# A change to a kernel

A Trainium2 kernel in raw Bass. Each change is traced through the code before it is run; then its result is given, and at the end why.

## The inputs

The reference program's inputs, by name, type and shape:

~~~text
L0_attn_a_x: float32 [8, 512, 256]
L0_attn_a_Wq: float32 [256, 1024]
L0_attn_a_Wk: float32 [256, 2048]
L0_attn_a_Wv: float32 [256, 2048]
L0_attn_a_Wb: float32 [256, 16]
L0_attn_a_Wa: float32 [256, 8]
L0_attn_a_A_log: float32 [8]
L0_attn_a_dt_bias: float32 [8]
L0_attn_a_conv_q_w: float32 [1024, 1, 4]
L0_attn_a_conv_k_w: float32 [2048, 1, 4]
L0_attn_a_conv_v_w: float32 [2048, 1, 4]
L0_attn_a_Wg: float32 [256, 1024]
L0_attn_a_norm_w: float32 [128]
L0_attn_a_Wo: float32 [1024, 256]
L0_attn_b_Wq: float32 [256, 2048]
L0_attn_b_Wk: float32 [256, 512]
L0_attn_b_Wv: float32 [256, 512]
L0_attn_b_Wg: float32 [2048, 4]
L0_attn_b_Wd: float32 [512, 4]
L0_attn_b_Wo: float32 [2048, 256]
L0_ffn_W1: float32 [512, 256]
L0_ffn_b1: float32 [512]
L0_ffn_W2: float32 [512, 512]
L0_ffn_b2: float32 [512]
L0_ffn_W3: float32 [256, 512]
L0_ffn_b3: float32 [256]
~~~

## The kernel

This version passes the check below. Parts that the changes do not touch are left out, as marked.

~~~python
from contextlib import ExitStack
import numpy as np
import concourse.bass as bass
from concourse import mybir
ACT = mybir.ActivationFunctionType
ALU = mybir.AluOpType
F32 = mybir.dt.float32
F32R = mybir.dt.float32r
AX_X = mybir.AxisListType.X
P = 128
B, L, D = 8, 512, 256
KD = D // P
TT = L // P
H = 8
NJ = 2
C = 64
# ... lines 17 to 25 left out
LEVELS = (4, 5, 6)
SM = 1 << LEVELS[0]
NSM = NC * P // SM
CONSTS = {}
_at = 0
for _name, _width in (("ident", P), ("ones", P), ("le_rep", P), ("gt_rep", P), ("pick0", P), ("pick1", P),
                      ("le", C), ("gt", C), ("reach", C), ("levels", len(LEVELS) * C), ("causal", P),
                      ("tails", TT * (TT - 1)), ("tail_count", TT), ("pick_group", HKV * P),
                      ("below", SM * SM), ("unit", SM * SM), ("first", SM)):
# ... lines 35 to 37 left out
def constants():
# ... lines 39 to 53 left out
    lev = np.zeros((P, len(LEVELS), C), np.float32)
    lev[:, -1, :] = -1.0
    for i, l in enumerate(LEVELS[:-1]):
        s = 1 << l
        for at in range(0, P, 2 * s):
            lev[at:at + s, i, 0:s] = -1.0
    put("levels", lev.reshape(P, len(LEVELS) * C))
    put("first", r[:, None] % (2 * SM) == np.arange(SM)[None, :])
    put("below", np.tile(-np.tril(np.ones((SM, SM)), -1).reshape(1, -1), (P, 1)))
    put("unit", np.tile(np.eye(SM).reshape(1, -1), (P, 1)))
# ... lines 64 to 70 left out
class Chain:
    def __init__(self, eng, sem):
        self.eng, self.sem, self.n, self.base = eng, sem, 0, 0
    def link(self, ins):
        self.n += 1
        ins.then_inc(self.sem, 1)
        self.eng.wait_ge(self.sem, self.base + self.n)
    def mark(self, ins):
        self.n += 1
        ins.then_inc(self.sem, 1)
# ... lines 81 to 83 left out
def build_tables(nc, io, sems):
    BH = B * H
    with ExitStack() as ctx:
        def sb(name, shape, dtype=F32):
            return ctx.enter_context(nc.sbuf_tensor(name, shape, dtype))
# ... lines 89 to 218 left out
        def _(act):
# ... lines 220 to 222 left out
            def root(b):
                act.wait_ge(s["t_mv"], b + 1)
                nc.scalar.activation(rstd[:], mv[:, :, 1], ACT.Sqrt, bias=eps[:]).then_inc(s["t_std"], 1)
# ... lines 226 to 249 left out
            nc.scalar.activation(a_exp[:], a_abs[:], ACT.Exp, scale=-1.0).then_inc(s["t_exp"], 1)
# ... lines 251 to 259 left out
        def _(dve):
# ... lines 261 to 274 left out
            def normed(b, par):
# ... lines 276 to 278 left out
                for m in range(TT):
                    ins = V.tensor_scalar(xn[:, m, :], x[par][:, m, :], mv[:, m, 0:1], rstd[:, m:m + 1], ALU.subtract, ALU.mult)
                ins.then_inc(s["t_xn"], 1)
# ... lines 282 to 302 left out
            ch.link(V.tensor_tensor(by_batch(a_in[:]), columns(NJ * H), per_head(heads[:, 0:H]), ALU.add))
            V.scalar_tensor_tensor(out=a_abs[:], in0=a_in[:], scalar=-1.0, in1=a_in[:], op0=ALU.mult, op1=ALU.max).then_inc(s["t_abs"], 1)
            dve.wait_ge(s["t_exp"], 1)
            ch.link(V.tensor_scalar(a_den[:], a_exp[:], 2.0, None, ALU.add))
# ... lines 307 to 309 left out
            ch.link(V.tensor_scalar(poly[:], z2[:], 2.0 / 17, 2.0 / 15, ALU.mult, ALU.add))
            for n in (13, 11, 9, 7, 5, 3, 1):
                ch.link(V.tensor_tensor(poly[:], poly[:], z2[:], ALU.mult))
                ch.link(V.tensor_scalar(poly[:], poly[:], 2.0 / n, None, ALU.add))
            ch.link(V.tensor_tensor(poly[:], poly[:], z[:], ALU.mult))
            ch.link(V.scalar_tensor_tensor(out=poly[:], in0=a_in[:], scalar=0.0, in1=poly[:], op0=ALU.max, op1=ALU.add))
# ... lines 316 to 328 left out
def delta_rule(nc, io, sems):
    with ExitStack() as ctx:
        def sb(name, shape, dtype=F32):
            return ctx.enter_context(nc.sbuf_tensor(name, shape, dtype))
# ... lines 333 to 336 left out
        HC = NC // 2
        QN = 4
# ... lines 339 to 347 left out
        ctab = some(QN, "g_ctab", [P, 2, NC])
        conv = some(2, "g_conv", [P, L])
        kT = some(QN, "g_kT", [P, L, NJ])
# ... lines 351 to 354 left out
        ss, rk2, rk, bk2, bk = (sb(f"g_{n}", [P, NC]) for n in ("ss", "rk2", "rk", "bk2", "bk"))
        ssq, floor = sb("g_ssq", [P, TT]), sb("g_floor", [P, TT])
        qden = some(QN, "g_qden", [P, TT])
        kend = some(QN, "g_kend", [P, NC, P])
        bv = some(2, "g_bv", [P, NC, P])
        U = some(2, "g_U", [P, NC, P])
        T = sb("g_T", [P, NC, P])
        Lm = some(2, "g_L", [P, NC, P])
        nu0, nu1 = sb("g_nu0", [P, NC, 2 * SM]), sb("g_nu1", [P, NC, 2 * SM])
        last = sb("g_last", [P, 2, HC, C])
        dm = sb("g_dm", [P, NC, C])
        dmt = some(2, "g_dmt", [P, NC, C])
        gam = some(2, "g_gam", [P, L])
        rep = sb("g_rep", [P, 3, P], F32R)
        gsum = sb("g_gsum", [P, 2, NC, C], F32R)
        at = some(QN, "g_at", [P, NC, P])
        qg = some(2, "g_qg", [P, NC, P])
        gate = some(QN, "g_gate", [P, L])
        S = some(2, "g_S", [P, P])
# ... lines 374 to 380 stand in the diff
        prod = sb("g_prod", [NSM, SM, SM])
        inv = sb("g_inv", [NSM, 2, SM, SM])
        scrap = sb("g_scrap", [P, 32])
        tiny = sb("g_tiny", [P, 1])
        lev = ps("g_lev", [P, 2, HC, P])
        r = [ps(f"g_r{i}", [P, L]) for i in range(4)]
        chn = ps("g_chn", [P, TT, P])
        ob = ps("g_ob", [P, TT, P])
        s = sems
        UNITS = B * H
        gate_b = lev[:, 1].rearrange("p c n -> p (c n)")
        BANK = {K0: r[0][:], K1: r[1][:], V0: r[2][:], QB: r[3][:], V1: r[2][:], GB: gate_b}
        TURN = {K0: 0, K1: 1, V0: 2, QB: 3, V1: 4}
        PROJ = {K0: 0, K1: 1, V0: 2, GB: 3, QB: 4, V1: 5}
# ... lines 395 to 397 left out
        def by_chunk(bank, n=P):
# ... lines 399 to 403 left out
        QUAD = [slice(i, i + 2 * SM) for i in range(0, P, 2 * SM)]
# ... lines 405 to 413 left out
        def blocks_of(name):
            ap = io[name]
            return bass.AP(tensor=ap.tensor, offset=ap.offset, ap=[[SM * P + SM, NSM], [P, SM], [1, SM]])
        NLV = len(LEVELS)
        START = {"d_proj": 1, "d_conv": 1, "d_silu": 2, "d_gate": 2, "d_store": 1, "d_kend": 2, "d_qg": 2, "d_at": 1, "d_on": 1,
                 "d_oT": 1, "d_U": 1, "d_L": 2, "d_bv": 2, "d_qsq": 1, "d_o": 2, "d_TU": 1, "d_zero": 1}
        block = ctx.enter_context(nc.Block())
        def units(eng, turn):
            with eng.Fori(0, B // 2) as i:
                for j in (0, 1):
                    b = i * 2 + j
                    for hp in range(H // QN):
                        for q in range(QN):
                            turn(b * H + hp * QN + q, q, b * (H // 2) + hp * (QN // 2) + q // 2, b, hp, j)
        @block.sync
        def _(sp):
            sp.dma_start(const[:], io["consts"]).then_inc(s["d_const"], 16)
            sp.dma_start(norm_w[:], io["norm_w"]).then_inc(s["d_const"], 16)
            def store(u):
                sp.wait_ge(s["d_oT"], u + 1)
# ... lines 434 to 444 left out
            def turn(u, q, pair, b, hp, j):
# ... lines 446 to 448 left out
                tap_rows(hp * QN + q + 1, 1 - par)
# ... lines 450 to 453 left out
                if hp * QN + q == 0:
# ... lines 455 to 457 left out
                weights(hp * QN + q + 2)
# ... lines 459 to 463 left out
                sp.wait_ge(s["d_un"], NLV * u + NLV - 1)
                sp.wait_ge(s["d_XT"], 32 * u + 32)
                rows_T = chunks_of("low_d").rearrange("p (c e) n -> p e c n", e=2)
                sp.dma_start(parity(T)[:, 0], rows_T[:, 0]).then_inc(s["d_TU"], 16)
                for to, of in ((slice(0, C), slice(C, P)), (slice(C, P), slice(0, C))):
                    sp.dma_start(parity(T)[to, 1], rows_T[of, 1]).then_inc(s["d_TU"], 16)
                sp.wait_ge(s["d_u"], NC * u + NC)
# ... lines 471 to 495 left out
        def _(pe):
            M = nc.tensor
            ident = cc["ident"]
            def project(u, par, n, j, pieces=(0, 1)):
                terms = [(a[par], c[j], k) for k in range(KD) for a, c in ((w_hi, x_hi), (w_hi, x_lo), (w_lo, x_hi))]
                for i, (a, c, k) in enumerate(terms):
                    if k not in pieces:
                        continue
                    mm = M.matmul(BANK[n], a[:, k, n, :], c[:, k, :], start=(i == 0), stop=(i == len(terms) - 1))
                if KD - 1 in pieces:
                    mm.then_inc(s["d_proj"], 1)
            def transposes(bank, src, n, sem, ready=None):
                dst = by_chunk(bank)
                for c in range(n):
                    if ready and c == n - 1:
                        ready()
                    mm = M.transpose(dst[:, c, :], src(c), ident)
# ... lines 513 to 516 left out
                    pe.wait_ge(s["d_L"], 2 * u + 4)
            def have_mask(u, li):
                pe.wait_ge(s["d_nus"], 2 * u + li + 1)
            def have_copy(u, li):
                pe.wait_ge(s["d_Tc"], 2 * u + li + 1)
            def have_U(u, li):
                pe.wait_ge(s["d_U"], NLV * u + li + 2)
            def nu_small(u, o):
                for p in range(HC):
                    for c in (2 * p, 2 * p + 1):
                        for i, at_ in enumerate(QUAD):
                            mm = M.matmul(lev[QUAD[home(i, c)], c % 2, p, 0:SM], Lm[o][at_, c, at_], U[o][at_, c, at_.start + SM:at_.stop], start=True, stop=True)
                mm.then_inc(s["d_nu"], 1)
            def un_small(u):
                for p in range(HC):
# ... lines 532 to 545 stand in the diff
                        for i in (0, 2):
                            a, d = QUAD[i], QUAD[i + 1]
                            mm = M.matmul(lev[QUAD[home(i, c)], c % 2, p, 4 * SM:6 * SM], Lm[o][d, c, a], U[o][d, c, d], start=True, stop=True)
                mm.then_inc(s["d_nu"], 1)
            def un_mid(u):
                for p in range(HC):
                    for c in (2 * p, 2 * p + 1):
                        for i in (0, 2):
                            a, h = QUAD[i], QUAD[home(i, c)]
                            mm = M.matmul(lev[a, c % 2, p, 6 * SM:8 * SM], T[h, c, a], nu1[h, c, :], start=True, stop=True)
                mm.then_inc(s["d_un"], 1)
            def nu_last(u, o):
                for p in range(HC):
                    for e in (0, 1):
                        c, h = 2 * p + e, slice(e * C, (e + 1) * C)
                        M.matmul(lev[h, 0, p, 0:C], U[o][0:C, c, 0:C], ident[0:C, 0:C], start=True, stop=True)
                        mm = M.matmul(lev[h, 1, p, C:P], Lm[o][C:P, c, 0:C], U[o][C:P, c, C:P], start=True, stop=True)
                mm.then_inc(s["d_nu"], 1)
            def un_last(u):
                for p in range(HC):
                    for e in (0, 1):
                        h = slice(e * C, (e + 1) * C)
                        mm = M.matmul(lev[0:C, e, p, 0:C], last[h, 0, p, :], last[h, 1, p, :], start=True, stop=True)
                mm.then_inc(s["d_un"], 1)
            def spread_end(u):
                pe.wait_ge(s["d_gm"], u + 1)
                M.matmul(dm_b[:], rep[:, 1, :], gsum[:, 1], start=True, stop=True).then_inc(s["d_dm"], 1)
            def spread_read(u):
                M.matmul(dmt_b[:], rep[:, 2, :], gsum[:, 0], start=True, stop=True).then_inc(s["d_dm"], 1)
            def spread_start(u):
                pe.wait_ge(s["d_exp"], 3 * u + 1)
                M.matmul(gam_b[:], rep[:, 0, :], gsum[:, 0], start=True, stop=True).then_inc(s["d_dm"], 1)
            def chain_ks(u, q, c):
                pe.wait_ge(s["d_S"], (NC - 1) * u + c)
                keys = kT[(q + 2) % QN][:].rearrange("p (c t) j -> p c (t j)", c=NC)
                M.matmul(chn[:, 0, :], keys[:, c, :], S[c % 2][:], start=True, stop=True).then_inc(s["d_ks"], 1)
            def chain_u(u, par, c):
                if c == 0:
                    pe.wait_ge(s["d_U"], NLV * u + 1)
                else:
                    pe.wait_ge(s["d_R"], (NC - 1) * u + c)
                M.matmul(chn[:, 1, :], U[par][:, c, :], bv[par][:, 0, :] if c == 0 else R[:], start=True, stop=True).then_inc(s["d_u"], 1)
            def chain_s(u, q, c, made, ready=None):
                if c == 0:
                    pe.wait_ge(s["d_kend"], 2 * made - 1)
                    pe.wait_ge(s["d_at"], made)
                pe.wait_ge(s["d_us"], NC * u + c + 1)
                if c < NC - 1:
                    M.matmul(chn[:, 2, :], kend[(q + 2) % QN][:, c, :], us[:], start=True, stop=True).then_inc(s["d_ds"], 1)
                dst = ob[:, c // 2, :]
                if c == 0:
                    pe.wait_ge(s["d_qg"], u + 1)
                    pe.wait_ge(s["d_oT"], u + 1)
                mm = M.matmul(dst, at[(q + 2) % QN][:, c, :], us[:], start=(c % 2 == 0), stop=False)
                if ready is not None:
                    ready()
                if c:
                    mm = M.matmul(dst, qg[q % 2][:, c, :], S[c % 2][:], start=False, stop=(c % 2 == 1))
                if c == NC - 1:
                    mm.then_inc(s["d_o"], 1)
            def turn(u, q, pair, b, hp, j, own=True, inverse=True):
                par = q % 2
                o = 1 - par
                jn = 1 - j if own and hp * QN + q == H - 1 else j
                made = u + 1 if inverse else u
                keys = lambda x: x[:].rearrange("p (c t) j -> p c (t j)", c=NC)
                def gram(e):
                    for p in range(HC):
                        k = keys(kT[q])[:, 2 * p + e, :]
                        mm = M.matmul(lev[:, e, p, :], k, k, start=True, stop=True)
                    mm.then_inc(s["d_gram"], 1)
                def read_out(hf):
                    dst = by_chunk(kq_b, C)
                    for c in range(hf * HC, (hf + 1) * HC):
                        mm = M.matmul(dst[:, c, :], keys(kT[q])[:, c, :], qT[:, c * C:(c + 1) * C], start=True, stop=True)
                    return mm
                if own or inverse:
# ... lines 623 to 658 left out
                if own:
                    pe.wait_ge(s["d_silu"], 5 * u + 6)
                    pe.wait_ge(s["d_kend"], 2 * u + 3)
                    pe.wait_ge(s["d_ksq"], 2 * u + 1)
                    read_out(0)
                chain_u(u, par, 4)
                if own:
                    read_out(1).then_inc(s["d_kq"], 1)
                chain_s(u, q, 4, made, (lambda: have_inverse(u, own)) if inverse else None)
                if inverse:
                    nu_small(u, o)
                chain_ks(u, q, 5)
                if own:
                    pe.wait_ge(s["d_kend"], 2 * u + 4)
                    pe.wait_ge(s["d_ksq"], 2 * u + 2)
                    transposes(qtr_b, lambda m: qT[:, m * P:(m + 1) * P], TT, s["d_qtr"])
                if inverse:
                    have_mask(u, 0)
                chain_u(u, par, 5)
                if inverse:
                    un_small(u)
                chain_s(u, q, 5, made)
                if own:
                    pe.wait_ge(s["d_conv"], 5 * u + 6)
                    spread_end(u + 1)
                    spread_read(u + 1)
                chain_ks(u, q, 6)
                if own:
                    if hp * QN + q == H - 1:
                        pe.wait_ge(s["d_x"], 32 * b + 64)
                    pe.wait_ge(s["d_wlo"], u + 2)
                    pe.wait_ge(s["d_at"], u + 2)
# ... lines 691 to 706 stand in the diff
                chain_u(u, par, 7)
                if own:
                    pe.wait_ge(s["d_silu"], 5 * u + 7)
                    pe.wait_ge(s["d_exp"], 3 * u + 5)
                    transposes(vtr_b[0], lambda c: keys(vT)[:, c, :], HC, s["d_vtr"])
                    pe.wait_ge(s["d_exp"], 3 * u + 6)
                    transposes(vtr_b[1], lambda c: keys(vT)[:, HC + c, :], HC, s["d_vtr"])
                chain_s(u, q, 7, made, (lambda: have_U(u, 1)) if inverse else None)
                if inverse:
                    nu_last(u, o)
                if own:
                    pe.wait_ge(s["d_qsq"], u + 2)
                    project(u + 1, 1 - par, K1, jn, (0,))
                if inverse:
                    have_copy(u, 1)
                if own:
                    project(u + 1, 1 - par, K1, jn, (1,))
                if inverse:
# ... lines 725 to 728 left out
                pe.wait_ge(s["d_on"], u + 2)
                for m in range(TT):
                    mm = M.transpose(ob[:, m, :], on[:, m, :], ident)
                mm.then_inc(s["d_ot"], 1)
                if inverse:
# ... lines 734 to 751 left out
            turn(UNITS + 1, 1, None, None, None, 0, own=False, inverse=False)
        @block.scalar
        def _(act):
            A = nc.scalar.activation
            def silu(u, q, n):
                act.wait_ge(s["d_conv"], 5 * u + TURN[n] + 2)
                dst = {K0: kT[q][:, :, 0], K1: kT[q][:, :, 1], V0: vT[:, :, 0], V1: vT[:, :, 1], QB: qT[:]}[n]
                if n == K0:
                    act.wait_ge(s["d_o"], u + 1)
                A(dst, conv[TURN[n] % 2][:], ACT.Silu).then_inc(s["d_silu"], 1)
            def first_tap(u, par, n):
                act.wait_ge(s["d_silu"], 5 * u + TURN[n] + 1)
                act.wait_ge(s["d_proj"], NB * u + 1 + PROJ[n] + 1)
                A(conv[TURN[n] % 2][:], BANK[n], ACT.Copy, scale=taps[par][:, n, CONV - 1:CONV]).then_inc(s["d_tap"], 1)
            def copy_u(u, c):
                act.wait_ge(s["d_u"], NC * u + c + 1)
                A(us[:], chn[:, 1, :], ACT.Copy).then_inc(s["d_us"], 1)
            def mask_small(u):
                act.wait_ge(s["d_nu"], NLV * u + 1)
                A(parity(nu0)[:, :, :, SM:2 * SM], lev[:, :, :, 0:SM], ACT.Copy, scale=levels[:, 0, 0:1]).then_inc(s["d_nus"], 1)
            def mask_mid(u):
# ... lines 773 to 779 stand in the diff
                    ins = A(dst, lev[QUAD[q], 0, :, 2 * SM:4 * SM].rearrange("p c (e n) -> p c e n", e=2), ACT.Copy)
                ins.then_inc(s["d_Tc"], 1)
            def copy_last(u):
                act.wait_ge(s["d_nu"], NLV * u + 3)
                ap = lev[:, 0, :, 0:C]
                both = bass.AP(tensor=ap.tensor, offset=ap.offset, ap=[list(ap.ap[0]), [HC * P + C, 2], [P, HC], [1, C]])
                A(last[:], both, ACT.Copy, scale=-1.0).then_inc(s["d_Tc"], 1)
            def decay_end(u):
                act.wait_ge(s["d_dm"], 3 * u + 1)
                A(dm[:].rearrange("p c n -> p (c n)"), dm_b[:], ACT.Exp).then_inc(s["d_exp"], 1)
            def decay_read(u, par):
                act.wait_ge(s["d_dm"], 3 * u + 2)
                A(dmt[par][:].rearrange("p c n -> p (c n)"), dmt_b[:], ACT.Exp).then_inc(s["d_exp"], 1)
            def decay_start(u, par):
                act.wait_ge(s["d_dm"], 3 * u + 3)
                A(gam[par][:], gam_b[:], ACT.Exp).then_inc(s["d_exp"], 1)
            def squares(u, hf):
                act.wait_ge(s["d_ktr"], 2 * u + 1 + hf)
                for c in range(hf * HC, (hf + 1) * HC):
                    ins = A(sq[:, c, :], by_chunk(ktr_b[hf])[:, c - hf * HC, :], ACT.Square, accum_out=ss[:, c:c + 1])
                ins.then_inc(s["d_ksq"], 1)
            def turn(u, q, pair=None, b=None, hp=None, j=None, own=True, inverse=True):
                par = q % 2
                copy_u(u, 0)
                if own:
                    A(tiny[:], tiny[:], ACT.Silu)
                    silu(u, q, K0)
                copy_u(u, 1)
                if own:
                    first_tap(u, par, V0)
                    act.wait_ge(s["d_proj"], NB * u + 1 + PROJ[GB] + 1)
                    act.wait_ge(s["d_oT"], u + 1)
                    A(gate[q][:], gate_b, ACT.Silu).then_inc(s["d_gate"], 1)
# ... lines 813 to 818 left out
                    silu(u, q, V0)
                copy_u(u, 3)
                if own:
                    act.wait_ge(s["d_qg"], u + 2)
                    silu(u, q, QB)
                    first_tap(u, par, V1)
                copy_u(u, 4)
                if inverse:
                    mask_small(u)
                if own:
                    silu(u, q, V1)
                copy_u(u, 5)
                if own:
                    act.wait_ge(s["d_qtr"], u + 1)
# ... lines 833 to 840 stand in the diff
                copy_u(u, 6)
                if own:
# ... lines 843 to 848 stand in the diff
                    first_tap(u + 1, 1 - par, K0)
                copy_u(u, 7)
                if own:
                    act.wait_ge(s["d_rk2"], u + 1)
                    A(rk[:], rk2[:], ACT.Sqrt).then_inc(s["d_rk"], 1)
                if inverse:
                    copy_last(u)
                act.wait_ge(s["d_o"], u + 3)
# ... lines 857 to 864 stand in the diff
            A(w_hi[0][:], w_raw[:], ACT.Copy).then_inc(s["d_whi"], 1)
            act.wait_ge(s["d_zero"], 1)
            decay_end(0)
            decay_read(0, 0)
            decay_start(0, 0)
            act.wait_ge(s["d_w0"], 16)
            first_tap(0, 0, K0)
            first_tap(0, 0, K1)
            units(act, turn)
            turn(UNITS, 0, own=False)
            turn(UNITS + 1, 1, own=False, inverse=False)
        @block.vector
        def _(dve):
            V = nc.vector
            ch = Chain(dve, s["d_dve"])
            PER, PRE, AFTER = 13, 3, 2
            LAST = 1
            def convolve(u, par, n, first, last):
                y, x = conv[TURN[n] % 2], BANK[n]
                for k in range(first, last):
# ... lines 885 to 889 left out
                    ins = V.scalar_tensor_tensor(out=y[:, k:L], in0=x[:, 0:L - k], scalar=tap, in1=y[:, k:L], op0=ALU.mult, op1=ALU.add)
                    if k < CONV - 1:
                        conv_link[0] = ch.mark(ins)
                    else:
                        ins.then_inc(s["d_conv"], 1)
            conv_link = [0]
            def add_small(u, o, quads):
                for i in quads:
                    to = parity(U[o])[QUAD[i], :, :, QUAD[i].start + SM:QUAD[i].stop]
                    ins = V.tensor_tensor(to, to, lev[QUAD[i], :, :, SM:2 * SM], ALU.add)
                return ins
            def add_mid(u, o):
                dve.wait_ge(s["d_un"], NLV * u + 2)
                for i in (0, 2):
                    to = parity(U[o])[QUAD[i], :, :, QUAD[i + 1]]
                    ins = V.tensor_tensor(to, to, lev[QUAD[i], :, :, 6 * SM:8 * SM], ALU.add)
                ins.then_inc(s["d_U"], 1)
            def add_last(u, o):
                dve.wait_ge(s["d_un"], NLV * u + 3)
                to = parity(U[o])[0:C, :, :, C:P]
                V.tensor_tensor(to, to, lev[0:C, :, :, 0:C], ALU.subtract).then_inc(s["d_U"], 1)
            def chain_R(u, q, c):
                dve.wait_ge(s["d_ks"], (NC - 1) * u + c)
                V.scalar_tensor_tensor(out=R[:], in0=chn[:, 0, :], scalar=ctab[(q + 2) % QN][:, 0, c:c + 1], in1=bv[q % 2][:, c, :],
                                       op0=ALU.mult, op1=ALU.add).then_inc(s["d_R"], 1)
            def chain_S(u, q, c):
                dve.wait_ge(s["d_ds"], (NC - 1) * u + c + 1)
                if c == 0:
                    ins = V.tensor_copy(S[1][:], chn[:, 2, :])
                else:
                    ins = V.scalar_tensor_tensor(out=S[(c + 1) % 2][:], in0=S[c % 2][:], scalar=ctab[(q + 2) % QN][:, 1, c:c + 1], in1=chn[:, 2, :],
                                                 op0=ALU.mult, op1=ALU.add)
                ins.then_inc(s["d_S"], 1)
            def lower(u, par, hf):
# ... lines 924 to 926 left out
                V.tensor_tensor(parity(Lm[par])[:, hf].rearrange("p c (t j) -> p c t j", j=NJ), lev[:, hf].rearrange("p c (t j) -> p c t j", j=NJ),
                                parity(dm)[:, hf].unsqueeze(3).to_broadcast([P, HC, C, NJ]), ALU.mult).then_inc(s["d_L"], 1)
            def end_keys(u, q, hf):
                V.tensor_tensor(half(kend[q], hf), by_chunk(ktr_b[hf]), tab[q % 2][:, 3, hf * HC:(hf + 1) * HC].unsqueeze(2).to_broadcast([P, HC, P]),
                                ALU.mult).then_inc(s["d_kend"], 1)
            def turn(u, q, pair=None, b=None, hp=None, j=None, own=True, inverse=True, base=None):
# ... lines 933 to 942 left out
                chain_S(u, q, 0)
# ... lines 944 to 948 left out
                chain_S(u, q, 1)
# ... lines 950 to 954 left out
                chain_S(u, q, 2)
# ... lines 956 to 965 left out
                    end_keys(u, q, 0)
                chain_S(u, q, 3)
                if own:
                    lower(u, par, 0)
                chain_R(u, q, 4)
                if own:
                    lower(u, par, 1)
                    convolve(u, par, V1, 1, 3)
                chain_S(u, q, 4)
                if own:
                    end_keys(u, q, 1)
                    convolve(u, par, V1, 3, 4)
                chain_R(u, q, 5)
                if own:
                    dve.wait_ge(s["d_kq"], u + 1)
                    dve.wait_ge(s["d_dp"], 2 * u + 1)
                    V.tensor_tensor(own_half(at[q]), pairs(by_chunk(kq_b, C)), pairs(dmt[par][:]), ALU.mult).then_inc(s["d_at"], 1)
                if inverse:
                    dve.wait_ge(s["d_un"], NLV * u + 1)
# ... lines 985 to 991 stand in the diff
                if own:
                    dve.wait_ge(s["d_qsq"], u + 2)
                    V.scalar_tensor_tensor(out=qden[q][:], in0=ssq[:], scalar=NORM_GUARD, in1=floor[:], op0=ALU.max, op1=ALU.mult)
                chain_R(u, q, 7)
                if inverse:
                    add_mid(u, o)
                if own:
                    dve.wait_ge(s[f"d_w{1 - par}"], 16 * (pair + par) + 16)
                    convolve(u + 1, 1 - par, K0, 1, 2)
                    dve.wait_ge(s["d_rk"], u + 1)
# ... lines 1002 to 1009 stand in the diff
                if inverse:
                    add_last(u, o)
                dve.wait_ge(s["d_ot"], u + 1)
                dve.wait_ge(s["d_store"], 16 * u + 17)
                V.scalar_tensor_tensor(out=oT[:], in0=ob[:].rearrange("p m n -> p (m n)"), scalar=norm_w[:], in1=gate[(q + 2) % QN][:],
                                       op0=ALU.mult, op1=ALU.mult).then_inc(s["d_oT"], 1)
                if own and PER != ch.n:
                    raise ValueError(f"links of one turn: {ch.n}")
            for t in (oT, *kT, *kend, *bv, *U):
                V.memset(t[:], 0.0)
            V.memset(scrap[:, 31:32], 0.0).then_inc(s["d_zero2"], 1)
            dve.wait_ge(s["d_zero"], 1)
            dve.wait_ge(s["d_const"], 32)
            V.tensor_copy(nu0[:, :, 0:SM], cc["first"].unsqueeze(1).to_broadcast([P, NC, SM]))
# ... lines 1024 to 1032 left out
            turn(UNITS + 1, 1, own=False, inverse=False, base=UNITS * PER + PRE + LAST)
        @block.gpsimd
        def _(pool):
            G = nc.gpsimd
            ch = Chain(pool, s["d_sub"])
            STEPS = 2 * (SM - 2) + 2
# ... lines 1039 to 1051 left out
            def substitute(u):
                pool.wait_ge(s["d_D"], 16 * u + 16)
                for k in range(1, SM - 1):
                    shape = [NSM, SM - 1 - k, k]
                    rest = small[:, k + 1:SM, 0:k]
                    ch.link(G.tensor_tensor(prod[:, 0:SM - 1 - k, 0:k], small[:, k + 1:SM, k:k + 1].to_broadcast(shape),
                                            small[:, k:k + 1, 0:k].to_broadcast(shape), ALU.mult))
                    ch.link(G.tensor_tensor(rest, rest, prod[:, 0:SM - 1 - k, 0:k], ALU.subtract))
                block_of = lambda name: cc[name][0:NSM].rearrange("p (i j) -> p i j", j=SM)
                ch.link(G.tensor_tensor(prod[:], small[:], block_of("below"), ALU.mult))
                G.tensor_tensor(inv[:, 0], prod[:], block_of("unit"), ALU.add)
                G.tensor_tensor(inv[:, 1], prod[:].rearrange("p i j -> p j i"), block_of("unit"), ALU.add).then_inc(s["d_X"], 1)
            def turn(u, q, pair, b, hp, j):
# ... lines 1065 to 1079 left out
                pool.wait_ge(s["d_o"], u + 3)
                span = lambda t: t[:].rearrange("p (i e n) -> p i e n", e=2, n=C)
                G.tensor_tensor(own_half(qg[par]), span(qT), span(gam[par]), ALU.mult).then_inc(s["d_qg"], 1)
                assert ch.n == STEPS
            for t in (tiny, T, *Lm, *at, *qg, *gate, *ctab):
                G.memset(t[:], 0.0)
            for t in qden:
                G.memset(t[:], 1.0)
            pool.wait_ge(s["d_whi"], 1)
            G.tensor_tensor(w_lo[0][:], w_raw[:], w_hi[0][:], ALU.subtract).then_inc(s["d_wlo"], 1)
            pool.wait_ge(s["d_zero2"], 1)
            at_col = 0
            for name, count in START.items():
                for _ in range(count):
                    G.memset(scrap[:, at_col:at_col + 1], 0.0).then_inc(s[name], 1)
                    at_col += 1
            pool.wait_ge(s["d_zero"], 1)
            pool.wait_ge(s["d_const"], 32)
            sums(0, 0, 0)
            units(pool, turn)
# ... lines 1100 to 1107 stand in the diff
            return ctx.enter_context(nc.sbuf_tensor(f"{p}_{name}", shape, dtype))
        def ps(name, shape):
            return ctx.enter_context(nc.psum_tensor(f"{p}_{name}", shape, F32))
        def parts(name, shape):
            return tuple(sb(f"{name}_{i}", shape, F32R) for i in ("hi", "lo"))
        s = {n: sems[f"{p}_{n}"] for n in FFN_SEMS}
        ident = sb("ident", [P, P])
        F1, F2 = io["w1T"].shape[1], io["w2T"].shape[1]
        N1, N2 = F1 // P, F2 // P
        raw_a = sb("raw_a", [P, max(N1 * F2, H * D)])
        raw_1, raw_3 = sb("raw_1", [P, KD * F1]), sb("raw_3", [P, N2 * D])
        w1, w2, w3 = parts("w1", [P, KD, F1]), parts("w2", [P, N1, F2]), parts("w3", [P, N2, D])
        b1, b2, b3 = sb("b1", [P, N1]), sb("b2", [P, N2]), sb("b3", [P, D])
        wo = parts("wo", [P, H, D]) if delta_out else None
# ... lines 1122 to 1150 left out
        def _(sp):
# ... lines 1152 to 1168 left out
            sp.dma_start(b1[:], io["b1"]).then_inc(s["bias"], 16)
            sp.dma_start(b2[:], io["b2"]).then_inc(s["bias"], 16)
            sp.dma_start(b3[:], io["b3"].partition_broadcast(P)).then_inc(s["bias"], 16)
# ... lines 1172 to 1194 left out
        def _(pe):
            M = nc.tensor
            def product(out, terms):
                n = 0
                for hi, lo, moving_hi, moving_lo in terms:
                    for a, c in ((hi, moving_hi), (lo, moving_hi), (hi, moving_lo)):
                        mm = M.matmul(out, a, c, start=(n == 0), stop=(n == 3 * len(terms) - 1))
# ... lines 1202 to 1212 left out
            def turn_rows(b):
                pe.wait_ge(s["xn"], b + 1)
                for k in range(KD):
                    for m in range(TT):
                        mm = M.transpose(xps[k][:, m * P:(m + 1) * P], xn[:, m, k * P:(k + 1) * P], ident[:])
# ... lines 1218 to 1261 left out
        def _(act):
            A = nc.scalar.activation
            def norm(b):
                act.wait_ge(s["mv"], b + 1)
                A(rstd[:], mv[:, :, 1], ACT.Sqrt, bias=eps[:]).then_inc(s["std"], 1)
            def columns(b):
                for k in range(KD):
                    act.wait_ge(s["tr"], KD * b + k + 1)
                    A(x_hi[:, k, :], xps[k][:], ACT.Copy).then_inc(s["x_hi"], 1)
            def heads(b, hs_):
                for h in hs_:
                    A(o_hi[:, h, :], oT[:, h, :], ACT.Copy).then_inc(s["o_hi"], 1)
            def relu(b, n, bias, done, free, first, sem):
# ... lines 1275 to 1277 left out
                A(hs[:, n, :], hid[n][:], ACT.Relu, bias=bias[:, n:n + 1]).then_inc(s[sem], 1)
            def high(b, n, hi, have, sem):
                act.wait_ge(s[have], 4 * b + n + 1)
                A(hi[:, n, :], hs[:, n, :], ACT.Copy).then_inc(s[sem], 1)
# ... lines 1282 to 1308 left out
            def split(i):
                pair, raw, name = weights[i]
                act.wait_ge(s[name], 16)
                A(flat(pair[0]), raw[:, 0:pair[0].shape[1] * pair[0].shape[2]], ACT.Copy).then_inc(s["w_hi"], 1)
# ... lines 1313 to 1324 left out
            act.wait_ge(s["bias"], 48)
# ... lines 1326 to 1332 left out
        def _(dve):
# ... lines 1334 to 1337 left out
            def norm(b, par):
                ch.turn(b * PER)
                dve.wait_ge(s[f"x{par}"], 8 * b - 8 * par + 16)
                for i in range(ADD):
                    dve.wait_ge(s["wo"], 2 * b + 1 + i)
                    t = x[par][:, 2 * i:2 * i + 2, :]
                    ch.link(V.tensor_tensor(t, t, wide[i][:], ALU.add))
# ... lines 1345 to 1348 left out
                for m in range(TT):
                    ins = V.bn_aggr(mv[:, m, :], stats[:, m, :])
                ins.then_inc(s["mv"], 1)
# ... lines 1352 to 1368 left out
            def result(b, par):
                dve.wait_ge(s["xb"], b + 1)
                for i in (0, 1):
                    dve.wait_ge(s["l3"], 2 * b + 1 + i)
                    t = xb[par][:, 2 * i:2 * i + 2, :]
                    V.tensor_tensor(t, t, wide[i][:], ALU.add).then_inc(s["y"], 1)
# ... lines 1375 to 1416 left out
        def _(pool):
# ... lines 1418 to 1420 left out
            def keep(b, par, first):
# ... lines 1422 to 1424 left out
                G.tensor_tensor(xb[par][:], x[par][:], b3[:].unsqueeze(1).to_broadcast([P, TT, D]), ALU.add).then_inc(s["xb"], 1)
# ... lines 1426 to 1428 left out
            pool.wait_ge(s["bias"], 48)
            keep(0, 0, True)
            turns(pool, turn)
FFN_SEMS = ["x0", "x1", "oT", "id", "bias", "wo_in", "w1_in", "w2_in", "w3_in", "w_hi", "w_lo", "o_hi", "o_lo", "y", "out0", "out1", "wo", "xn", "tr",
            "x_hi", "x_lo", "l1", "l2", "l3", "h1", "h1_hi", "h1_lo", "h2", "h2_hi", "h2_lo",
            "mv", "std", "xin", "xb", "eps", "dve"]
def attention(nc, io, sems, src, dst):
    with ExitStack() as ctx:
        def sb(name, shape, dtype=F32):
            return ctx.enter_context(nc.sbuf_tensor(f"a_{name}", shape, dtype))
        def ps(name, shape):
            return ctx.enter_context(nc.psum_tensor(f"a_{name}", shape, F32))
        def two(name, shape, dtype=F32):
# ... lines 1442 to 1464 left out
        bias = two("bias", [P, TT, L])
# ... lines 1466 to 1469 left out
        one, ones = sb("one", [P, P]), sb("ones", [P, P], F32R)
# ... lines 1471 to 1554 left out
        def _(pe):
            M = nc.tensor
            def product(dst_, terms):
                n = 0
                for hi, lo, moving_hi, moving_lo in terms:
                    for a, c in ((hi, moving_hi), (lo, moving_hi), (hi, moving_lo)):
                        mm = M.matmul(dst_, a, c, start=(n == 0), stop=(n == 3 * len(terms) - 1))
                        n += 1
                return mm
            def columns_of(k, bank):
                for m in range(TT):
                    mm = M.transpose(bank[:, m * P:(m + 1) * P], xn[:, m, k * P:(k + 1) * P], ident)
# ... lines 1567 to 1575 left out
            def tail_rows(bp):
                for n in range(HKV):
                    for m in range(1, TT):
                        mm = M.matmul(pb[:, TAIL * P + n * TAIL:TAIL * P + (n + 1) * TAIL], v[bp][:, m, n * P:(n + 1) * P],
# ... lines 1580 to 1599 left out
            def flag_rows(t):
                pe.wait_ge(s["dg"], t + 1)
                M.matmul(pb[:, 0:TAIL * P], ones[:], dg[:].rearrange("p i n -> p (i n)"), start=True, stop=True).then_inc(s["ftr"], 1)
            def turn_probs(t, g, fresh=False):
# ... lines 1604 to 1608 left out
                for k in range(TT):
                    bank, at = place[k]
                    for i in range(k, TT):
                        mm = M.transpose(tp[bank][:, at + (i - k) * P:at + (i - k + 1) * P], pr[g % 2][:, i, k * P:(k + 1) * P], ident)
                    if k != 2:
                        mm.then_inc(s["ptr"], 1)
            def values(t, n, g, bp, fresh=False):
# ... lines 1616 to 1621 left out
                for k in range(TT):
                    mm = M.matmul(out[:, k * P:L], v[bp][:, k, at], pt[g % 2][:, first[k]:first[k] + L - k * P], start=(k == 0), stop=(k == TT - 1))
                mm.then_inc(s["pv"], 1)
            def project_out(t, tp_, half):
                if half == 0:
                    pe.wait_ge(s["oT"], G * t + G)
                for j, m in enumerate((2 * half, 2 * half + 1)):
                    for g in range(G):
                        mm = M.matmul(pb[:, j * D:(j + 1) * D], oT[tp_][:, g, m * P:(m + 1) * P], wo[tp_][:, g, :], start=(g == 0), stop=(g == G - 1))
# ... lines 1631 to 1749 left out
        def _(act):
            A = nc.scalar.activation
            def norm(b):
                act.wait_ge(s["mv"], b + 1)
                A(rstd[:], mv[:, :, 1], ACT.Sqrt, bias=eps[:]).then_inc(s["std"], 1)
            def columns(b, bp, k, bank):
                act.wait_ge(s["tr"], KD * b + k + 1)
                A(x_hi[bp][:, k, :], bank[:], ACT.Copy).then_inc(s["x_hi"], 1)
            def gate(b):
                act.wait_ge(s["gc"], b + 1)
                A(sig[:], sig[:], ACT.Exp, scale=-1.0).then_inc(s["sig"], 1)
            def value_rows(b, bp, m):
                act.wait_ge(s["vp"], TT * b + m + 1)
                A(v[bp][:, m, :], pb[:], ACT.Copy).then_inc(s["v"], 1)
            def split_w(t, wp):
                act.wait_ge(s["w"], 16 * t + 16)
                A(w_hi[wp][:], w[:], ACT.Copy).then_inc(s["w_hi"], 1)
            def key(t, tp_):
                act.wait_ge(s["k"], t + 1)
                A(k_hi[tp_][:], pa[:], ACT.Copy).then_inc(s["k_hi"], 1)
            def query(t, g):
                act.wait_ge(s["q"], G * t + g + 1)
                A(q_hi[g % 2][:], pa[:], ACT.Copy).then_inc(s["q_hi"], 1)
            def exps(t, g, tiles=range(TT)):
                for i in tiles:
                    act.wait_ge(s["lg"], G * TT * t + g * TT + i + 1)
                    A(pr[g % 2][:, i, 0:width(i)], pr[g % 2][:, i, 0:width(i)], ACT.Exp, scale=-1.0, bias=low[g % 2][:, i:i + 1],
                      accum_out=tot[g % 2][:, i:i + 1]).then_inc(s["ex"], 1)
            def evac(t, g):
                act.wait_ge(s["ptr"], 3 * G * t + 3 * g + 2)
                A(pt[g % 2][:, first[1]:first[2]], tp[1][:, 0:L - P], ACT.Copy).then_inc(s["pta"], 1)
                act.wait_ge(s["ptr"], 3 * G * t + 3 * g + 3)
                A(pt[g % 2][:, first[2]:first[2] + 3 * P], tp[2][:, 0:3 * P], ACT.Copy).then_inc(s["pta"], 1)
# ... lines 1783 to 1827 left out
            A(wv_hi[:], kb[1][:, 0:KD, :], ACT.Copy).then_inc(s["wv_hi"], 1)
# ... lines 1829 to 1838 left out
        def _(dve):
# ... lines 1840 to 1843 left out
            def stats_of(b):
                pch.turn(b * PRO)
                dve.wait_ge(s["xl"], 16 * b + 16)
                for m in range(TT):
                    ins = V.bn_stats(stats[:, m, :], xl[:, m, :])
                pch.link(ins)
                V.memset(spare[:], 0.0)
                for m in range(TT):
                    ins = V.bn_aggr(mv[:, m, :], stats[:, m, :])
                ins.then_inc(s["mv"], 1)
            def scale_rows(b):
# ... lines 1855 to 1857 left out
                for m in range(TT):
                    ins = V.tensor_scalar(xn[:, m, :], xl[:, m, :], mv[:, m, 0:1], rstd[:, m:m + 1], ALU.subtract, ALU.mult)
                ins.then_inc(s["xn"], 1)
# ... lines 1861 to 1866 left out
            def gate_end(b):
                pch.turn(b * PRO, 2)
                dve.wait_ge(s["sig"], b + 1)
                pch.link(V.tensor_scalar(sig[:], sig[:], 1.0, None, ALU.add))
# ... lines 1871 to 1876 left out
                V.scalar_tensor_tensor(out=keep[:].rearrange("p n m -> p m n"), in0=brow[:], scalar=1.0 / SCALE, in1=pen[:], op0=ALU.mult, op1=ALU.add).then_inc(s["keep"], 1)
# ... lines 1878 to 1884 left out
            def diagonal(t, tp_, n, bp, count):
                dve.wait_ge(s[f"kb{bp}"], count)
                ap = bias[tp_][:, :, 0:P]
# ... lines 1888 to 1895 left out
            def logits(t, g, tp_, fresh=False):
# ... lines 1897 to 1902 left out
                for i in range(TT):
                    dve.wait_ge(s["sc"], TT * j + i + 1)
                    V.memset(mark[:, i:i + 1], 0.0)
                    V.tensor_tensor_reduce(pr[g % 2][:, i, 0:width(i)], sc[i % 2][:, 0:width(i)], bias[tp_][:, i, 0:width(i)],
                                           -SCALE, 3.0e38, ALU.add, ALU.min, low[g % 2][:, i:i + 1]).then_inc(s["lg"], 1)
# ... lines 1908 to 1917 left out
            def head_out(t, tp_, g):
                dve.wait_ge(s["pv"], G * t + g + 1)
                dve.wait_ge(s["frow"], t + 1)
                V.tensor_tensor(oT[tp_][:, g, :], out[:], tl[tp_][:], ALU.add).then_inc(s["oT"], 1)
            def normalise(t, g):
# ... lines 1923 to 1925 left out
                ch.link(V.tensor_tensor(cnt[:], cnt[:], tot[g % 2][:], ALU.add))
                ch.link(V.reciprocal(rec[:], cnt[:]))
                for i in range(TT):
                    ins = V.tensor_scalar(pr[g % 2][:, i, 0:width(i)], pr[g % 2][:, i, 0:width(i)], rec[:, i:i + 1], None, ALU.mult)
                ins.then_inc(s["nrm"], 1)
# ... lines 1931 to 1933 left out
            def add_out(t, bp, half):
                dve.wait_ge(s["y"], 2 * t + 1 + half)
                xi = x[bp][:, 2 * half:2 * half + 2, :]
                V.tensor_tensor(xi, xi, pb[:].rearrange("p (m d) -> p m d", m=2), ALU.add).then_inc(s["xadd"], 1)
# ... lines 1938 to 1998 left out
            V.tensor_copy(ones[:], one[:]).then_inc(s["one"], 1)
# ... lines 2000 to 2025 left out
        def _(pool):
# ... lines 2027 to 2034 left out
            def spread(tp_, n, bp, count):
                pool.wait_ge(s[f"kb{bp}"], count)
                for i in range(1, TT):
                    ins = Gp.tensor_tensor(bias[tp_][:, i:i + 1, 0:i * P], kb[bp][:, n:n + 1, 0:i * P], zero.to_broadcast([P, 1, i * P]), ALU.add)
                ins.then_inc(s["bp"], 1)
# ... lines 2040 to 2078 left out
def kernel(**inputs):
# ... lines 2080 to 2095 left out
    arrays = {
# ... lines 2097 to 2104 left out
        "w1T": f["W1"].T, "w2T": f["W2"].T, "w3T": f["W3"].T,
        "b1": f["b1"].reshape(-1, P).T, "b2": f["b2"].reshape(-1, P).T, "b3": f["b3"],
        "w_groups": np.concatenate([groups(t["Wq"]), groups(t["Wk"]), groups(t["Wv"])], axis=3),
        "wo_b": t["Wo"], "wqT": t["Wq"].T, "wvT": t["Wv"].T, "wg": t["Wg"], "wd": t["Wd"],
# ... lines 2109 to 2125 left out
~~~

## The check

Each version is built for the chip and then run in the instruction-level simulator with its race detector on. The run must end, and the outputs must be finite and agree with the reference within bounds. A version can fail by a data race, a semaphore race, a deadlock, NaN or inf, wrong values, a read of memory that it has not written, or a refusal by the build. The simulator fills memory that was never written with NaN and refuses most reads of bytes that still belong to an earlier tile. The race detector takes semaphore waits and drains, with what follows from them, as order. Queue order serves between TensorE's matmuls and transposes, except in the row-tile case below; on another engine it does not order a compute instruction's write after an earlier compute instruction's read, whatever the distance. It also counts as data races, when nothing orders them, two engines on one PSUM bank and 32-partition quadrant, reads included; two matmuls from different row tiles of one tiling mode into one bank and quadrant; and two Pool instructions in which different Q7 cores both read or both write the same 16 partitions, the cores being counted from each operand's start partition. A wait on an engine's compute instruction covers its earlier compute instructions. Most reads of SBUF or PSUM bytes last written under another tensor's name are refused, padding included.

## Change 1, to the kernel above

~~~diff
--- before.py
+++ after.py
@@ -374,7 +374,7 @@
         R = sb("g_R", [P, P])
         us = sb("g_us", [P, P])
         osq = sb("g_osq", [P, TT, P])
-        oss, oden, osd, orec = (sb(f"g_{n}", [P, TT]) for n in ("oss", "oden", "osd", "orec"))
+        oss, osd, orec = (sb(f"g_{n}", [P, TT]) for n in ("oss", "osd", "orec"))
         on = sb("g_on", [P, TT, P])
         oT = sb("g_oT", [P, L])
         small = sb("g_small", [NSM, SM, SM])
@@ -532,14 +532,16 @@
                     for c in (2 * p, 2 * p + 1):
                         for i, at_ in enumerate(QUAD):
                             h = QUAD[home(i, c)]
-                            M.matmul(lev[at_, c % 2, p, SM:2 * SM], T[h, c, at_], nu0[h, c, SM:2 * SM], start=True, stop=True)
+                            mm = M.matmul(lev[at_, c % 2, p, SM:2 * SM], T[h, c, at_], nu0[h, c, SM:2 * SM], start=True, stop=True)
+                mm.then_inc(s["d_un"], 1)
+            def turn_small(u):
                 for p in range(HC):
                     for c in (2 * p, 2 * p + 1):
                         for i in (0, 2):
                             h = QUAD[home(i, c)]
                             first = T[h, c, QUAD[i].start:QUAD[i].start + SM]
                             mm = M.matmul(lev[h, 0, p, (2 + c % 2) * SM:(3 + c % 2) * SM], nu0[h, c, :], first, start=True, stop=True)
-                mm.then_inc(s["d_un"], 1)
+                mm.then_inc(s["d_T"], 1)
             def nu_mid(u, o):
                 for p in range(HC):
                     for c in (2 * p, 2 * p + 1):
@@ -691,16 +693,17 @@
                     project(u + 1, 1 - par, K0, jn, (0,))
                 if inverse:
                     have_U(u, 0)
-                    have_copy(u, 0)
                 chain_u(u, par, 6)
                 if inverse:
                     nu_mid(u, o)
+                    turn_small(u)
                 chain_s(u, q, 6, made)
                 if own:
                     project(u + 1, 1 - par, K0, jn, (1,))
                     spread_start(u + 1)
                 if inverse:
                     have_mask(u, 1)
+                    have_copy(u, 0)
                 chain_ks(u, q, 7)
                 if inverse:
                     un_mid(u)
@@ -773,7 +776,7 @@
                 act.wait_ge(s["d_nu"], NLV * u + 2)
                 A(parity(nu1), lev[:, :, :, 4 * SM:6 * SM], ACT.Copy, scale=levels[:, 1, 0:1]).then_inc(s["d_nus"], 1)
             def copy_small(u):
-                act.wait_ge(s["d_un"], NLV * u + 1)
+                act.wait_ge(s["d_T"], u + 1)
                 for q in (0, 2):
                     ap = T[QUAD[q], :, QUAD[q].start:QUAD[q].start + SM]
                     dst = bass.AP(tensor=ap.tensor, offset=ap.offset, ap=[list(ap.ap[0]), [2 * P, HC], [P + (C if q == 0 else -C), 2], [1, SM]])
@@ -833,8 +836,6 @@
                     for m in range(TT):
                         ins = A(sqq[:, m, :], by_chunk(qtr_b)[:, m, :], ACT.Square, accum_out=ssq[:, m:m + 1])
                     ins.then_inc(s["d_qsq"], 1)
-                if inverse:
-                    copy_small(u)
                 if own:
                     act.wait_ge(s["d_L"], 2 * u + 4)
                     decay_end(u + 1)
@@ -843,6 +844,7 @@
                     decay_read(u + 1, 1 - par)
                 if inverse:
                     mask_mid(u)
+                    copy_small(u)
                 if own:
                     decay_start(u + 1, 1 - par)
                     act.wait_ge(s[f"d_w{1 - par}"], 16 * (pair + par) + 16)
@@ -857,8 +859,10 @@
                 for m in range(TT):
                     ins = A(osq[:, m, :], ob[:, m, :], ACT.Square, accum_out=oss[:, m:m + 1])
                 ins.then_inc(s["d_osq"], 1)
-                act.wait_ge(s["d_oden"], u + 1)
-                A(osd[:], oden[:], ACT.Sqrt).then_inc(s["d_osd"], 1)
+                act.wait_ge(s["d_osq"], u + 1)
+                for m in range(TT):
+                    ins = A(osd[:, m:m + 1], oss[:, m:m + 1], ACT.Sqrt, scale=1.0 / P, bias=qden[(q + 2) % QN][:, m:m + 1])
+                ins.then_inc(s["d_osd"], 1)
                 if own:
                     first_tap(u + 1, 1 - par, K1)
             act.wait_ge(s["d_wr"], 16)
@@ -985,7 +989,6 @@
                     add_small(u, o, (1, 3))
                 chain_S(u, q, 5)
                 if inverse:
-                    dve.wait_ge(s["d_Tc"], 2 * u + 1)
                     add_small(u, o, (0, 2)).then_inc(s["d_U"], 1)
                 chain_R(u, q, 6)
                 chain_S(u, q, 6)
@@ -1002,8 +1005,6 @@
                     ch.link(V.tensor_tensor(bk[:], rk[:], tab[par][:, 0, :], ALU.mult))
                     values(0)
                     values(1)
-                dve.wait_ge(s["d_osq"], u + 1)
-                V.scalar_tensor_tensor(out=oden[:], in0=oss[:], scalar=1.0 / P, in1=qden[(q + 2) % QN][:], op0=ALU.mult, op1=ALU.add).then_inc(s["d_oden"], 1)
                 dve.wait_ge(s["d_osd"], u + 1)
                 ch.link(V.reciprocal(orec[:], osd[:]))
                 V.tensor_tensor(on[:], ob[:], orec[:].unsqueeze(2).to_broadcast([P, TT, P]), ALU.mult).then_inc(s["d_on"], 1)
@@ -1100,8 +1101,8 @@
 D_SEMS = ["d_const", "d_zero", "d_zero2", "d_x", "d_w0", "d_w1", "d_wr", "d_whi", "d_wlo", "d_tab0", "d_tab1", "d_store", "d_blank", "d_Ls", "d_D", "d_X", "d_XT", "d_TU", "d_sub",
           "d_proj", "d_tap", "d_rep", "d_gm", "d_dm", "d_exp", "d_conv", "d_silu", "d_gate", "d_ktr", "d_ksq", "d_rk2", "d_rk",
           "d_qtr", "d_qsq", "d_vtr", "d_bv", "d_kq", "d_at", "d_gram", "d_L", "d_dp",
-          "d_kend", "d_qg", "d_nu", "d_nus", "d_un", "d_U", "d_Tc",
-          "d_ks", "d_R", "d_u", "d_us", "d_ds", "d_S", "d_o", "d_osq", "d_oden", "d_osd", "d_on", "d_ot", "d_oT", "d_dve"]
+          "d_kend", "d_qg", "d_nu", "d_nus", "d_un", "d_U", "d_T", "d_Tc",
+          "d_ks", "d_R", "d_u", "d_us", "d_ds", "d_S", "d_o", "d_osq", "d_osd", "d_on", "d_ot", "d_oT", "d_dve"]
 def feed_forward(nc, io, sems, p, src, dst, delta_out):
     with ExitStack() as ctx:
         def sb(name, shape, dtype=F32):
~~~

### Trace

1. The hunks in order.
- `oden` is dropped from the `[P, TT]` tiles.
- PE: `un_small` now ends after its product into `lev[at_, c % 2, p, SM:2 * SM]` and increments `d_un` there. The second loop becomes `turn_small`, writing `lev[h, 0, p, (2 + c % 2) * SM:...]` and incrementing the new `d_T`.
- PE turn: `have_copy(u, 0)` moves from before `chain_u` 6 to after `have_mask(u, 1)`; `turn_small(u)` is issued directly behind `nu_mid`.
- ACT: `copy_small` waits on `d_T >= u + 1` and moves from after the `sqq` squares to after `mask_mid`.
- ACT: `osd` becomes four Sqrt activations of `oss` with `scale=1.0 / P` and bias `qden[(q + 2) % QN]`, behind a wait on `d_osq`.
- DVE: the `d_Tc` wait before `add_small(u, o, (0, 2))` goes, and so do the `d_osq` wait and the `oden` instruction.
- The semaphore list loses `d_oden` and gains `d_T`.

2. `oden` and the semaphores. The printed writer, reader, increment and wait of `oden` and `d_oden` are all removed. `START` names neither `d_oden` nor `d_T`, so `d_T` counts from 0: turn u brings it to u + 1, which is what `copy_small` waits for. One name replaces another, so the total is unchanged.

3. The new Sqrt: are its operands ordered? `oss` is written by the accumulating squares, whose last increments `d_osq`; `act.wait_ge(s["d_osq"], u + 1)` covers all four. `qden[(q + 2) % QN]` was written by DVE in turn u - 2, before `chain_R(u - 2, q, 7)`. That increments `d_R`, `chain_u` 7 on PE waits for it, and ACT's `copy_u` waits for `d_u`. For u = 0 and 1 the bytes are the Pool memset to 1.0, and ACT waits `d_zero`, raised by a later Pool instruction. A [P, 1] bias pointer with an immediate scale is a legal ACTIVATE.

4. Write after read in that place. Could turn u + 1 overwrite `osd` or `oss` before turn u has read them? ACT's squares in turn u + 1 follow `d_o >= u + 4`, from `chain_s` of turn u + 1. At c = 0 that run waits `d_oT >= u + 2`, which with the start of 1 is DVE's `oT` of turn u. DVE's `oT` stands after the reciprocal of turn u, and before that DVE waited `d_osd >= u + 1`, which covers ACT's reads of `oss`. The chain closes both. The slot of `qden` read in turn u is rewritten by DVE in turn u + 2, after DVE's `d_osd` wait of turn u.

5. DVE without the `d_osq` wait: DVE reads `ob` only after `d_osd >= u + 1`, a later ACT instruction than the squares, so PSUM sharing of `ob` stays ordered. `oden` was not linked, so `PER` = 13 is untouched.

6. `add_small` without the `d_Tc` wait. It reads `lev[QUAD[i], :, :, SM:2 * SM]` after `d_un >= NLV * u + 1`. Is another engine then on `lev`? PE's next `lev` writes are in `nu_mid`, behind `have_U(u, 0)`, which waits `d_U >= 3u + 2`. With `START` 1 that is the increment of `add_small(0, 2)`, whose wait covers `(1, 3)` too. On ACT, `mask_small` is complete, since PE had `have_mask(u, 0)` before `un_small`, and `copy_small` now comes only after `turn_small`. Nothing overlaps.

7. Deadlock? PE: `chain_u` 6, `nu_mid`, `turn_small`, then `chain_s` 6, `spread_start`, `have_mask(u, 1)`, `have_copy(u, 0)`. ACT: `copy_u` 6, `decay_read`, `mask_mid`, `copy_small`, `decay_start`, `copy_u` 7. `mask_mid` needs `d_nu` 3u + 2 and `copy_small` needs `d_T` u + 1, both issued before PE needs anything from them. `d_Tc` goes to 2u + 1 in `copy_small` and 2u + 2 in `copy_last`, matching `2 * u + li + 1`. No cycle appears. `un_mid` reads T after `have_copy`, so the assembled T is in time.

8. `turn_small` beside `mask_mid`: who else touches `lev` at that moment? The tile is [128, 2, 4, 128] fp32, so `lev[:, 0]` is 4 × 128 × 4 = 2048 bytes per partition, one bank, and `lev[:, 1]` another. PE issues `nu_mid(u, o)`, whose last matmul raises `d_nu` to 3u + 2, and without any wait issues `turn_small(u)`: 4 × 2 × 2 = 16 matmuls into `lev[h, 0, ...]`, columns `2 * SM` to `4 * SM` (32 to 63).
ACT's `mask_mid` has one wait, `act.wait_ge(s["d_nu"], NLV * u + 2)`, then reads `lev[:, :, :, 4 * SM:6 * SM]`, columns 64 to 95 of both halves on all 128 partitions. With u = 0, `d_nu` = 2 releases it while the 16 matmuls are just being issued.

9. Does anything order them? ACT's earlier waits in the turn (`d_u` for chunk 6, `d_dm` for `decay_read`) name matmuls issued before `nu_mid`. The wait on `d_T` stands after `mask_mid`, in `copy_small`. In the other direction, PE waits for `mask_mid` only at `have_mask(u, 1)`, which stands after `turn_small`. So neither side waits for the other. The columns differ, but the Trainium skill's PSUM page says that two engines on one bank and 32-partition quadrant collide even at disjoint columns, with no arbitration by the hardware. `home` is not printed, yet any `h` it returns lies within the partitions `mask_mid` reads. In the version before, after `nu_mid` the PE wrote `lev` again only in `un_mid`, behind `have_mask(u, 1)`. u = 0, a middle turn and the last inverse turn are alike.

10. `turn_small` beside `nu_mid` on PE. `nu_mid` reads rows `Lm[o][d, ...]` with d = QUAD[1] or QUAD[3] and writes quadrant `home(i, c)`, in half `c % 2`. `turn_small` reads rows h and writes quadrant h of half 0. `copy_small` places columns of even c for i = 0 in quadrant 0, which suggests home(0, even) = 0. Then row tile 1 and row tile 0 both write quadrant 0 of bank 0 with no wait between them, a second unordered pair of the kind that queue order does not cover. As `home` is unseen this one is secondary, and its kind is the same.

11. Weighing. The Sqrt move, the dropped `oden` and the dropped `d_Tc` wait are ordered, and no cycle or unwritten read shows. The PE writes of `turn_small` against ACT's `mask_mid` read in the bank of `lev[:, 0]` have no order on any schedule, from the first turn with `inverse`. A detector that goes by waits should report it, before any value is compared. The forecast is a data race on PSUM.

Verdict before the run: it fails with a data race (chance of passing: 3 in 100).

### Result

The version failed with a data race.

~~~text
PsumBankConflict: PSUM bank conflict (core 0): PE WRITE(g_lev) and the earlier PE WRITE(g_lev) both use PSUM bank 0, partitions 0-31, and nothing orders them: the earlier instruction is PE instruction #416 and engine PE is only synchronized with PE instructions through #399. PSUM collision: two Tensor Engine matmuls from different row tiles (stationary operands at SBUF partitions 32 and 0, tiling mode 32x32) write the same PSUM bank quadrant (partitions 0-31 and 0-31) without ordering. The PE array runs different row tiles of one tiling mode concurrently; on trn2 this is NRT error 1004 (PSUM_COLLISION) at 4 or more fp32 columns per matmul and silently wrong sums at 1-2 columns.
Prior Instruction I-1924 :  PE Matmult out=[dt.float32@g_lev_set+448:[[1024, 32], [1, 32]]] in=[dt.float32@g_U1_set+33568:[[1024, 32], [1, 32]], dt.float32@g_L1_set+33536:[[1024, 32], [1, 32]]] start_tensor_calc=True stop_tensor_calc=True tile_size=(32, 32) tile_position=(32, 0) 
Current Instruction I-1928 :  PE Matmult out=[dt.float32@g_lev_set+32:[[1024, 32], [1, 16]]] in=[dt.float32@g_T_set:[[1024, 32], [1, 16]], dt.float32@g_nu0_set:[[256, 32], [1, 32]]] start_tensor_calc=True stop_tensor_calc=True tile_size=(32, 32) tile_position=(0, 0) 
  F
~~~

## Trying a fix

Step 10 found it: I-1924 is `nu_mid` (U1 by L1, row tile 32), I-1928 `turn_small` (T by nu0, row tile 0), both in `lev` bank 0, partitions 0-31. Steps 8 and 9 add `mask_mid`; issuing `turn_small` behind `have_mask(u, 1)` orders both pairs.

~~~diff
--- before.py
+++ after.py
@@ -697,5 +697,4 @@
                 if inverse:
                     nu_mid(u, o)
-                    turn_small(u)
                 chain_s(u, q, 6, made)
                 if own:
@@ -704,7 +703,8 @@
                 if inverse:
                     have_mask(u, 1)
-                    have_copy(u, 0)
+                    turn_small(u)
                 chain_ks(u, q, 7)
                 if inverse:
+                    have_copy(u, 0)
                     un_mid(u)
                 chain_u(u, par, 7)
~~~

`mask_mid` waits for `nu_mid` and raises `d_nus`, so `have_mask(u, 1)` puts `turn_small` after both. `copy_small` then waits `d_T`, and `have_copy(u, 0)` holds `un_mid` until T is assembled. ACT reaches `copy_small` without needing anything PE issues later, so no cycle appears; the counts are unchanged. The remaining risk is a fault hidden so far, in the moved Sqrt or in left-out lines that use `lev`. Chance of passing: 88 in 100.

The patched version passed the check.

The pass bears out that placing `turn_small` behind `have_mask(u, 1)` orders it after `nu_mid` and `mask_mid`, and no hidden fault showed. The patched version was not run on a chip. The patch cures the fault with a wait that already stood there. It keeps the split, `d_T` and the moved Sqrt. It gives up issuing `turn_small` directly behind `nu_mid`, beside `mask_mid`.

## Why change 1 failed

The deciding rule stands in the message and on the Trainium skill's PSUM page: different row tiles of one tiling mode may not write one bank quadrant unordered, even at disjoint columns. That page measures error 1004 at 4 or more fp32 columns, so the chip has this fault too.

Before the change these matmuls sat inside `un_small`, ahead of its `d_un`. `add_small` waits for that, and `have_U(u, 0)` waits for `add_small` before `nu_mid`.

The trace in hindsight. The forecast of a data race on PSUM was right, but its leading cause was not the reported one. Steps 8 and 9 put `turn_small` against ACT's `mask_mid`; the message names two PE writes. Step 10 had that pair, inferring `home` from `copy_small`, and the prior output at partition 0 confirms home(0, 6) = 0.

Step 10's "this one is secondary" is false: it is what the check met first. Step 11's "should report it", said of the ACT pair, was not borne out: the report names only the PE pair, so the other stays untested.

Step 9's "wrote `lev` again only in `un_mid`" is false: `nu_last` and `un_last` write it later too.

The ACT pair is unordered by the printed waits, yet no run reported it. The patched version lacks it: `turn_small` follows `have_mask(u, 1)`, which waits for the `d_nus` that `mask_mid` raises.

To carry over. When a group of PE matmuls is moved, compare each one's row tile (stationary start partition) and its output bank and quadrant with those of the groups it now stands next to. Where two row tiles of one tiling mode write the same quadrant of the same bank, look for an order between them from a semaphore wait or a drain, direct or through another engine, because queue order does not serve.
